# Edge MLP moved from quadrant-tiled matmuls to whole-array block-diagonal matmuls, with a new layout for the radial features, the first-layer weight and the MLP's SBUF and PSUM buffers

A Trainium2 kernel in raw Bass, reviewed for correctness before it was run.

## The reference

~~~python
import numpy as np
import jax
import jax.numpy as jnp
def _softmax(x, axis=-1):
    return jax.nn.softmax(x, axis=axis)
def _gelu(x):
    return jax.nn.gelu(x, approximate=True)
def _silu(x):
    return jax.nn.silu(x)
def _sigmoid(x):
    return jax.nn.sigmoid(x)
def _layernorm(x, axis=-1, eps=1e-05):
    m = jnp.mean(x, axis=axis, keepdims=True)
    v = jnp.var(x, axis=axis, keepdims=True)
    return (x - m) / jnp.sqrt(v + eps)
def _scatter_add(tgt, idx, src, axis=0):
    return tgt.at[idx].add(src)
def _segment_sum(src, seg, n):
    return jax.ops.segment_sum(src, seg, n)
kernel_name = 'mk_gnn_resnorm_d1_gnn_r8_10d2af'
def setup_inputs(seed: int=0):
    np.random.seed(seed)
    _w = jnp.asarray
    def _rec_inputs():
        import jax
        import jax.numpy as jnp
        _gk = jax.random.key(seed)
        x = -0.0003713 + 1 * jax.random.normal(jax.random.fold_in(_gk, 1), (6250, 256), jnp.float32)
        _s = jax.random.randint(jax.random.fold_in(_gk, 2), (100000,), 0, 6250, jnp.int32)
        _d = jax.random.randint(jax.random.fold_in(_gk, 3), (100000,), 0, 6250, jnp.int32)
        _loop = jnp.arange(6250, dtype=jnp.int32)
        src = jnp.concatenate([_s, _d, _loop])
        dst = jnp.concatenate([_d, _s, _loop])
        _o = jnp.argsort(dst, stable=True)
        src = src[_o]
        dst = dst[_o]
        edge_attr_16 = -0.000153872 + 1.00011 * jax.random.normal(jax.random.fold_in(_gk, 11), (206250, 16), jnp.float32)
        edge_attr_4 = 0.0007022 + 0.999661 * jax.random.normal(jax.random.fold_in(_gk, 12), (206250, 4), jnp.float32)
        return (x, src, dst, edge_attr_16, edge_attr_4)
    x, src, dst, edge_attr_16, edge_attr_4 = _rec_inputs()
    def _L0_gnn_setup():
        import jax, jax.numpy as jnp
        import numpy as np
        N, E, C, R, HID = (6250, 62500, 64, 16, 64)
        key = jax.random.key(seed)
        ks = jax.random.split(key, 24)
        g = lambda k, shape, s=1.0: jax.random.normal(k, shape, dtype=jnp.float32) * s
        cs = C ** (-0.5)
        inp = {'h': g(ks[0], (N, 4 * C)), 'edge_index': jax.random.randint(ks[1], (2, E), 0, N), 'edge_sh': g(ks[2], (E, 4)), 'edge_rbf': g(ks[3], (E, R)), 'W_up0': g(ks[4], (C, C), cs), 'W_up1': g(ks[5], (C, C), cs), 'M1': g(ks[6], (R, HID), R ** (-0.5)), 'M2': g(ks[7], (HID, HID), HID ** (-0.5)), 'M3': g(ks[8], (HID, HID), HID ** (-0.5)), 'M4': g(ks[9], (HID, 4 * C), HID ** (-0.5)), 'W_lin0': g(ks[10], (C, C), cs), 'W_lin1': g(ks[11], (C, C), cs), 'Wsc0': g(ks[12], (C, C), cs), 'Wsc1': g(ks[13], (C, C), cs), 'Wc0': g(ks[14], (C, 5)), 'Wc1': g(ks[15], (C, 4)), 'WB0': g(ks[16], (C, C), cs), 'WB1': g(ks[17], (C, C), cs), 'gamma0': jnp.ones((C,), jnp.float32), 'beta0': jnp.zeros((C,), jnp.float32), 'gamma1': jnp.ones((C,), jnp.float32)}
        return inp
    _L0_gnn_all = _L0_gnn_setup()
    _L0_gnn_in = {k: v for k, v in _L0_gnn_all.items() if k in ('W_up0', 'W_up1', 'M1', 'M2', 'M3', 'M4', 'W_lin0', 'W_lin1', 'Wsc0', 'Wsc1', 'Wc0', 'Wc1', 'WB0', 'WB1', 'gamma0', 'beta0', 'gamma1')}
    del _L0_gnn_all
    return {'x': x, 'src': src, 'dst': dst, 'edge_attr_16': edge_attr_16, 'edge_attr_4': edge_attr_4, 'L0_gnn_W_up0': _L0_gnn_in['W_up0'], 'L0_gnn_W_up1': _L0_gnn_in['W_up1'], 'L0_gnn_M1': _L0_gnn_in['M1'], 'L0_gnn_M2': _L0_gnn_in['M2'], 'L0_gnn_M3': _L0_gnn_in['M3'], 'L0_gnn_M4': _L0_gnn_in['M4'], 'L0_gnn_W_lin0': _L0_gnn_in['W_lin0'], 'L0_gnn_W_lin1': _L0_gnn_in['W_lin1'], 'L0_gnn_Wsc0': _L0_gnn_in['Wsc0'], 'L0_gnn_Wsc1': _L0_gnn_in['Wsc1'], 'L0_gnn_Wc0': _L0_gnn_in['Wc0'], 'L0_gnn_Wc1': _L0_gnn_in['Wc1'], 'L0_gnn_WB0': _L0_gnn_in['WB0'], 'L0_gnn_WB1': _L0_gnn_in['WB1'], 'L0_gnn_gamma0': _L0_gnn_in['gamma0'], 'L0_gnn_beta0': _L0_gnn_in['beta0'], 'L0_gnn_gamma1': _L0_gnn_in['gamma1']}
def reference(x, src, dst, edge_attr_16, edge_attr_4, L0_gnn_W_up0, L0_gnn_W_up1, L0_gnn_M1, L0_gnn_M2, L0_gnn_M3, L0_gnn_M4, L0_gnn_W_lin0, L0_gnn_W_lin1, L0_gnn_Wsc0, L0_gnn_Wsc1, L0_gnn_Wc0, L0_gnn_Wc1, L0_gnn_WB0, L0_gnn_WB1, L0_gnn_gamma0, L0_gnn_beta0, L0_gnn_gamma1):
    import jax
    import jax.numpy as jnp
    def _L0_gnn_ref(h, edge_index, edge_sh, edge_rbf, W_up0, W_up1, M1, M2, M3, M4, W_lin0, W_lin1, Wsc0, Wsc1, Wc0, Wc1, WB0, WB1, gamma0, beta0, gamma1):
        import jax, jax.numpy as jnp
        import numpy as np
        N, E, C, R, HID = (6250, 62500, 64, 16, 64)
        n = h.shape[0]
        h0 = h[:, :C]
        h1 = h[:, C:].reshape(n, C, 3)
        up0 = h0 @ W_up0
        up1 = jnp.einsum('ncx,cd->ndx', h1, W_up1)
        r = jax.nn.silu(edge_rbf @ M1)
        r = jax.nn.silu(r @ M2)
        r = jax.nn.silu(r @ M3)
        tpw = (r @ M4).reshape(-1, 4, C)
        snd, rcv = (edge_index[0], edge_index[1])
        x0 = up0[snd]
        x1 = up1[snd]
        sh0 = edge_sh[:, 0]
        sh1 = edge_sh[:, 1:]
        inv3 = 1.0 / jnp.sqrt(jnp.float32(3.0))
        m0e = tpw[:, 0] * x0 * sh0[:, None] + tpw[:, 3] * jnp.einsum('ecx,ex->ec', x1, sh1) * inv3
        m1e = tpw[:, 1][:, :, None] * x0[:, :, None] * sh1[:, None, :] + tpw[:, 2][:, :, None] * x1 * sh0[:, None, None]
        msg0 = jax.ops.segment_sum(m0e, rcv, num_segments=n)
        msg1 = jax.ops.segment_sum(m1e, rcv, num_segments=n)
        A0 = msg0 @ W_lin0
        A1 = jnp.einsum('ncx,cd->ndx', msg1, W_lin1)
        sc0 = h0 @ Wsc0
        sc1 = jnp.einsum('ncx,cd->ndx', h1, Wsc1)
        vv = jnp.sum(A1 * A1, -1)
        B0 = Wc0[:, 0] * A0 + Wc0[:, 1] * A0 * A0 + Wc0[:, 2] * vv + Wc0[:, 3] * A0 ** 3 + Wc0[:, 4] * A0 * vv
        B1 = (Wc1[:, 0] + Wc1[:, 1] * A0 + Wc1[:, 2] * A0 * A0 + Wc1[:, 3] * vv)[..., None] * A1
        o0 = B0 @ WB0 + sc0
        o1 = jnp.einsum('ncx,cd->ndx', B1, WB1) + sc1
        eps = jnp.float32(1e-05)
        mu = jnp.mean(o0, 0)
        xc = o0 - mu
        var = jnp.mean(xc * xc, 0)
        n0 = xc * jax.lax.rsqrt(var + eps) * gamma0 + beta0
        nrm1 = jnp.mean(jnp.sum(o1 * o1, -1) / 3.0, 0)
        n1 = o1 * (jax.lax.rsqrt(nrm1 + eps) * gamma1)[None, :, None]
        return jnp.concatenate([n0, n1.reshape(n, 3 * C)], -1)
    edge_index = jnp.stack([src, dst])
    x = _layernorm(x + _L0_gnn_ref(x, edge_index, edge_attr_4, edge_attr_16, L0_gnn_W_up0, L0_gnn_W_up1, L0_gnn_M1, L0_gnn_M2, L0_gnn_M3, L0_gnn_M4, L0_gnn_W_lin0, L0_gnn_W_lin1, L0_gnn_Wsc0, L0_gnn_Wsc1, L0_gnn_Wc0, L0_gnn_Wc1, L0_gnn_WB0, L0_gnn_WB1, L0_gnn_gamma0, L0_gnn_beta0, L0_gnn_gamma1), axis=-1)
    return x
_drawn_inputs = setup_inputs
def setup_inputs(seed=0):
    import zlib
    import numpy as np
    out = dict(_drawn_inputs(seed))
    spreads = {'L0_gnn_gamma0': (1.0, 0.2), 'L0_gnn_beta0': (0.0, 0.1), 'L0_gnn_gamma1': (1.0, 0.2)}
    factors = {'L0_gnn_Wsc0': 3.198}
    for name, (base, spread) in spreads.items():
        noise = np.random.default_rng([zlib.crc32(name.encode()), seed]).standard_normal(out[name].shape)
        drawn = base * np.exp(spread * noise) if base else spread * noise
        out[name] = jnp.asarray(drawn.astype(out[name].dtype))
    for name, factor in factors.items():
        out[name] = (out[name] * factor).astype(out[name].dtype)
    return out
~~~

## The kernel before

This version passed the check below.

Parts that the change does not touch are left out, as marked.

~~~python
from contextlib import ExitStack
import concourse.bass as bass
from concourse import mybir
P = 128
C = 64
COMP = 4
F = COMP * C
R = 16
N = 6250
E = 206250
G = 4
U = 4
W = 32
SETCOLS = G // 2 * P
GROUPS = -(-E // (U * G * P)) * U
USED = -(-E // (G * P))
LAST_I = GROUPS // U - 1
TILES = GROUPS * G
HALF = -(-N // (2 * P)) * P
NODES = 2 * HALF
CH = 200
CHUNKS = HALF // CH
UPT = 5
XRING = 4
OUTRING = 3
UPCHUNKS = NODES // (UPT * P)
NTILES = HALF // P
RING = 5
ACCW = NODES + W
EPS = 1e-5
TBLOCK = 101
assert USED - LAST_I * U == 3 and HALF % CH == 0 and NTILES % RING == 0 and CHUNKS % 2 == 0 and UPCHUNKS % 2 == 0 and GROUPS % TBLOCK == 0
LAST_FULL = (N - HALF) // P
LAST_ROWS = N - HALF - LAST_FULL * P
UP_A, UP_B, M2D, M3D, WB0D, WB1D, SC0D, SC1D, LIN0_LO, LIN1_LO, LIN1_HI = range(11)
f32 = mybir.dt.float32
f32r = mybir.dt.float32r
i32 = mybir.dt.int32
u32 = mybir.dt.uint32
ALU = mybir.AluOpType
ACT = mybir.ActivationFunctionType
X = mybir.AxisListType.X
# ... lines 43 to 50 left out
SCHEDULE = (
    ((0, 0, 0), (1, 0, 1), (0, 1, 2), (1, 1, 3), (0, 2, 2), (1, 2, 3), (0, 3, 2), (1, 3, 3)),
    ((2, 0, 0), (3, 0, 1), (2, 1, 2), (3, 1, 3),
     (2, 3, 0), (3, 3, 1), (2, 2, 2), (3, 2, 3)),
)
STARTS = SCHEDULE[0][:4]
STOPS = SCHEDULE[1][-4:]
def build(nc, x_pairs, x_sets, src, dst, sh, rbf, w, out):
    up_table = nc.dram_tensor("up_table", (NODES, F), f32, kind="Internal").ap()
    with ExitStack() as whole:
        def sb(name, shape, dt=f32, ctx=whole):
            return ctx.enter_context(nc.sbuf_tensor(name, shape, dt))
        def sem(name):
            return whole.enter_context(nc.semaphore(name))
        wts = sb("wts", [P, 11, P])
        m1v = sb("m1v", [P, G, C])
        m4 = sb("m4", [P, F])
        wc0 = sb("wc0", [P, 5])
        wc1 = sb("wc1", [P, 4])
        gamma0 = sb("gamma0", [P, 1])
        beta0 = sb("beta0", [P, 1])
        gamma1 = sb("gamma1", [P, 1])
        ident = sb("ident", [P, P])
        pair = sb("pair", [P, P])
        eps = sb("eps", [P, 1])
        fold = sb("fold", [P, W])
        acc = sb("acc", [P, 2, ACCW])
        x_all = sb("x_all", [P, COMP, HALF])
        with ExitStack() as edges:
            src_all = sb("src_all", [P, TILES], u32, edges)
            rel = sb("rel", [P, TILES], f32, edges)
            sh_all = sb("sh_all", [P, TILES, COMP], f32, edges)
            start_row = sb("start_row", [1, GROUPS], i32, edges)
            passes = sb("passes", [1, 1], i32, edges)
            columns = sb("columns", [P, W], f32, edges)
            rbf_first = sb("rbf_first", [P, 2, P], f32, edges)
            sh_loaded = sem("sh_loaded")
            prepare(nc, w, x_pairs, src, dst, sh, rbf, rbf_first, wts, m1v, m4, wc0, wc1, gamma0, beta0, gamma1, ident, pair,
                    fold, eps, acc, up_table, src_all, rel, sh_all, start_row, passes, columns, sh_loaded, sem)
            edge_phase(nc, edges, rbf, rbf_first, x_sets, x_all, up_table, m1v, m4, wts, fold, acc, src_all, rel, sh_all,
                       start_row, passes, columns, sh_loaded, sem)
        with ExitStack() as nodes:
            node_phase(nc, nodes, x_all, wts, wc0, wc1, gamma0, beta0, gamma1, ident, pair, eps, acc, out, sem)
def prepare(nc, w, x_pairs, src, dst, sh, rbf, rbf_first, wts, m1v, m4, wc0, wc1, gamma0, beta0, gamma1, ident, pair, fold, eps,
            acc, up_table, src_all, rel, sh_all, start_row, passes, columns, sh_loaded, sem):
    up_cleared = sem("up_weights_cleared")
    cleared = sem("weights_cleared")
    zeroed = sem("constants_zeroed")
    made = sem("constants_made")
    iota_made = sem("iota_made")
    up_weights = sem("up_weights_loaded")
    weights = sem("weights_loaded")
    scaled = sem("m4_scaled")
    x_loaded = [sem(f"x_loaded{b}") for b in range(XRING)]
    stored = [sem(f"up_stored{b}") for b in range(OUTRING)]
    product = sem("up_product")
# ... lines 107 to 110 left out
    transposed = sem("window_transposed")
    blocks = GROUPS // TBLOCK
    lo, hi = slice(0, C), slice(C, 2 * C)
    LOWEST, SPREAD, HIGHEST = 2, 4, 8
    with ExitStack() as ctx:
        def sb(name, shape, dt=f32):
            return ctx.enter_context(nc.sbuf_tensor(name, shape, dt))
# ... lines 118 to 120 left out
        iota_i = sb("iota_i", [P, W], i32)
        low = sb("low", [P, GROUPS])
        low_t = sb("low_t", [TBLOCK, blocks])
        low_b = sb("low_b", [TBLOCK, blocks, P])
        start = sb("start", [P, GROUPS])
        high = sb("high", [P, 1])
        high_1 = sb("high_1", [1, 1])
        high_i = sb("high_i", [1, 2], i32)
        up_ps = ctx.enter_context(nc.psum_tensor("up_ps", [P, 2, UPT + 1, F], f32))
        window_ps = ctx.enter_context(nc.psum_tensor("window_ps", [P, 2, 512], f32))
        rows = up_table.rearrange("(p n) f -> p n f", p=P)
        block = ctx.enter_context(nc.Block())
        @block.sync
        def _(sp):
            def load(c):
                if c >= XRING:
                    sp.wait_ge(product, c - XRING + 1)
                sp.dma_start(xin[:, c % XRING], x_pairs[:, c]).then_inc(x_loaded[c % XRING], 16)
            sp.wait_ge(up_cleared, 1)
            for tile, a, b in ((UP_A, "W_up0", "W_up1"), (UP_B, "W_up1", "W_up1")):
                sp.dma_start(wts[lo, tile, lo], w[a]).then_inc(up_weights, 16)
                sp.dma_start(wts[hi, tile, hi], w[b]).then_inc(up_weights, 16)
            load(0)
            sp.dma_start(dst_i[:, :], dst).then_inc(dst_loaded, 16)
            for c in range(1, UPCHUNKS):
                load(c)
            sp.dma_start(src_all[:, :], src).then_inc(src_loaded, 16)
            for g in range(2):
                sp.dma_start(rbf_first[:, g, :], rbf[g]).then_inc(src_loaded, 16)
            sp.wait_ge(src_loaded, 48)
        @block.tensor
        def _(pe):
            def multiply(c):
# ... lines 154 to 156 left out
                for t in range(UPT):
                    nc.tensor.matmul(up_ps[:, c % 2, t, 0:P], xin[:, c % XRING, 0, t * P:(t + 1) * P],
                                     wts[:, UP_A, :], start=True, stop=True)
                    last = nc.tensor.matmul(up_ps[:, c % 2, t, P:2 * P], xin[:, c % XRING, 1, t * P:(t + 1) * P],
                                            wts[:, UP_B, :], start=True, stop=True)
                last.then_inc(product, 1)
            pe.wait_ge(up_weights, 64)
            for c in range(2):
# ... lines 165 to 167 left out
            for k in range(blocks):
                last = nc.tensor.transpose(window_ps[0:TBLOCK, 0, k * P:(k + 1) * P],
                                           low[:, k * TBLOCK:(k + 1) * TBLOCK], ident[:, :])
            last.then_inc(transposed, 1)
            for c in range(2, 4):
                multiply(c)
            pe.wait_ge(done, SPREAD)
            for k in range(blocks):
                last = nc.tensor.matmul(window_ps[:, 1, k * TBLOCK:(k + 1) * TBLOCK], low_b[:, k, :],
                                        ident[0:TBLOCK, 0:TBLOCK], start=True, stop=True)
            last.then_inc(transposed, 1)
            for c in range(4, UPCHUNKS):
                multiply(c)
            pe.wait_ge(done, HIGHEST)
            nc.tensor.transpose(window_ps[0:1, 0, 0:P], high[:, 0:1], ident[:, :]).then_inc(transposed, 1)
        @block.scalar
        def _(act):
            for c in range(UPCHUNKS):
# ... lines 186 to 190 left out
                act.dma_start(rows[:, c * UPT:(c + 1) * UPT, :], up_out[:, c % OUTRING]).then_inc(stored[c % OUTRING], 16)
            act.dma_start(sh_all[:, :, :], sh).then_inc(sh_loaded, 16)
            for b in range(OUTRING):
                act.wait_ge(stored[b], 16 * -(-(UPCHUNKS - b) // OUTRING))
        @block.gpsimd
        def _(pool):
            nc.gpsimd.iota(iota_i[:, :], pattern=[[1, W]], base=0, channel_multiplier=0).then_inc(iota_made, 1)
            nc.gpsimd.memset(ident[:, :], 0.0).then_inc(zeroed, 1)
            nc.gpsimd.memset(pair[:, :], 0.0).then_inc(zeroed, 1)
            nc.gpsimd.memset(fold[:, :], 0.0).then_inc(zeroed, 1)
            pool.wait_ge(zeroed, 3)
            nc.gpsimd.affine_select(out=ident[:, :], in_=ident[:, :], compare_op=ALU.not_equal, fill=1.0,
                                    base=0, pattern=[[-1, P]], channel_multiplier=1).then_inc(made, 1)
            pool.wait_ge(cleared, 2)
            def put(dst, src):
                pool.dma_start(dst, src).then_inc(weights, 16)
            put(m4[lo, :], w["M4"])
            put(m4[hi, :], w["M4"])
            for r in range(2):
                for j in range(G):
                    put(m1v[r * C + j * R:r * C + (j + 1) * R, j, :], w["M1"])
            for tile, name in ((M2D, "M2"), (M3D, "M3"), (WB0D, "WB0"), (WB1D, "WB1"), (SC0D, "Wsc0"),
                               (SC1D, "Wsc1")):
                put(wts[lo, tile, lo], w[name])
                put(wts[hi, tile, hi], w[name])
            put(wts[lo, LIN0_LO, lo], w["W_lin0"])
            put(wts[lo, LIN1_LO, lo], w["W_lin1"])
            put(wts[hi, LIN1_HI, lo], w["W_lin1"])
            for half in (lo, hi):
                put(wc0[half, :], w["Wc0"])
                put(wc1[half, :], w["Wc1"])
                for column, name in ((gamma0, "gamma0"), (beta0, "beta0"), (gamma1, "gamma1")):
                    put(column[half, :], w[name].rearrange("(c a) -> c a", a=1))
            for n, shift in enumerate((0, C, -C)):
                nc.gpsimd.affine_select(out=pair[:, :], in_=pair[:, :], compare_op=ALU.not_equal, fill=1.0,
                                        base=shift, pattern=[[-1, P]], channel_multiplier=1).then_inc(made, 1)
                pool.wait_ge(made, n + 2)
            for n in range(P // W):
                nc.gpsimd.affine_select(out=fold[:, :], in_=fold[:, :], compare_op=ALU.not_equal, fill=1.0,
                                        base=-W * n, pattern=[[-1, W]], channel_multiplier=1).then_inc(made, 1)
                pool.wait_ge(made, n + 5)
        @block.vector
        def _(dve):
            count = [0]
            def step(ins):
                count[0] += 1
                ins.then_inc(done, 1)
                dve.wait_ge(done, count[0])
            nc.vector.memset(wts[:, UP_A:UP_B + 1, :], 0.0).then_inc(up_cleared, 1)
            nc.vector.memset(wts[:, UP_B + 1:, :], 0.0).then_inc(cleared, 1)
            nc.vector.memset(m1v[:, :, :], 0.0).then_inc(cleared, 1)
            nc.vector.memset(eps[:, :], EPS)
            dve.wait_ge(iota_made, 1)
            nc.vector.tensor_copy(columns[:, :], iota_i[:, :])
            dve.wait_ge(dst_loaded, 16)
            step(nc.vector.tensor_copy(rel[:, :], dst_i[:, :]))
            step(nc.vector.tensor_reduce(low[:, :], rel[:, :].rearrange("p (g t) -> p g t", t=G), X, ALU.min))
            assert count[0] == LOWEST
            dve.wait_ge(transposed, 1)
            step(nc.vector.tensor_reduce(low_t[:, :],
                                         window_ps[0:TBLOCK, 0, :].rearrange("g (k p) -> g k p", p=P), X, ALU.min))
            step(nc.vector.tensor_copy(low_b[:, :, :], low_t[:, :].unsqueeze(2).broadcast_to([TBLOCK, blocks, P])))
            assert count[0] == SPREAD
            nc.vector.memset(acc[:, :, :], 0.0)
            dve.wait_ge(transposed, 2)
            step(nc.vector.tensor_copy(start[:, :], window_ps[:, 1, 0:GROUPS]))
            step(nc.vector.tensor_copy(start_row[:, :], start[0:1, :]))
            rel3 = rel[:, :].rearrange("p (g t) -> p g t", t=G)
            step(nc.vector.tensor_tensor(rel3, rel3, start[:, :].unsqueeze(2).broadcast_to([P, GROUPS, G]),
                                         ALU.subtract))
            step(nc.vector.tensor_reduce(high[:, :], rel[:, :], X, ALU.max))
            assert count[0] == HIGHEST
            dve.wait_ge(weights, 16 * 35)
            nc.vector.tensor_scalar(m4[:, 3 * C:4 * C], m4[:, 3 * C:4 * C], 3.0 ** -0.5, None,
                                    ALU.mult).then_inc(scaled, 1)
            dve.wait_ge(transposed, 3)
            step(nc.vector.tensor_reduce(high_1[:, :], window_ps[0:1, 0, 0:P], X, ALU.max))
            step(nc.vector.tensor_copy(high_i[:, 0:1], high_1[:, :]))
            step(nc.vector.tensor_scalar(high_i[:, 1:2], high_i[:, 0:1], W.bit_length() - 1, None,
                                         ALU.arith_shift_right))
            step(nc.vector.tensor_scalar(passes[:, :], high_i[:, 1:2], 1.0, None, ALU.add))
def edge_phase(nc, ctx, rbf, rbf_first, x_sets, x_all, up_table, m1v, m4, wts, fold, acc, src_all, rel, sh_all, start_row,
               passes, columns, sh_loaded, sem):
    def sb(name, shape, dt=f32):
        return ctx.enter_context(nc.sbuf_tensor(name, shape, dt))
    idx = sb("idx", [P, U, G], u32)
    rbf_t = sb("rbf_t", [P, 2, P])
    hid = sb("hid", [P, 2, 2, SETCOLS])
    r3 = sb("r3", [P, 2, 2, SETCOLS])
    xg = sb("xg", [P, U, G, F])
    prod = sb("prod", [P, 2, G, 8, C])
    shot = sb("shot", [P, U, G, COMP, W])
    quarters = sb("quarters", [P, 2, F])
    mlp_ps = ctx.enter_context(nc.psum_tensor("mlp_ps", [P, 2, 512], f32))
    radial_ps = ctx.enter_context(nc.psum_tensor("radial_ps", [P, 2, G, F], f32))
    sum_ps = ctx.enter_context(nc.psum_tensor("sum_ps", [P, 512], f32))
    shared_ps = ctx.enter_context(nc.psum_tensor("shared_ps", [P, 512], f32))
    folded_ps = shared_ps[:, 0:2 * W].rearrange("p (h w) -> p h w", h=2)
    onehot_ps = shared_ps[:, P:P + G * W].rearrange("p (t w) -> p t w", t=G)
    columns_ps = shared_ps[:, 2 * P:2 * P + W]
    rbf_loaded = [sem(f"rbf_loaded{q}") for q in range(2)]
    gathered = [sem(f"gathered{b}") for b in range(U)]
    idx_staged = sem("idx_staged")
    gather_gate = sem("gather_gate")
    tile_gate = sem("tile_gate")
    x_all_loaded = sem("x_all_loaded")
    mlp_product = sem("mlp_product")
    mlp_active = sem("mlp_active")
    radial_ready = sem("radial_ready")
    columns_made = sem("columns_made")
# ... lines 301 to 306 left out
    added = sem("added")
    per_pass = [*rbf_loaded, x_all_loaded, idx_staged, gather_gate, tile_gate, mlp_product, mlp_active, radial_ready, columns_made,
                onehot_made, shot_made, prod_ready, summed, moved, folded, added]
    n_passes = nc.values_load(passes[0:1, 0:1], min_val=1, max_val=N // W + 1)
    with nc.Fori(0, n_passes) as k:
        earlier = k * (16 * G * (GROUPS // U))
        with nc.Block() as block:
            @block.sync
            def _(sp):
                def load(i, q):
                    if not first(i, 2):
                        sp.wait_ge(mlp_product, (i - 1) * 6 + q * 3 + 1)
                    sp.dma_start(rbf_t[:, q, :], rbf[bass.ds(i * 2 + q, 1), :, :].rearrange("a r c -> r (a c)"))\
                      .then_inc(rbf_loaded[q], 16)
                for q in range(2):
# ... lines 322 to 326 left out
                for k in range(COMP):
                    sp.dma_start(x_all[:, k, :], x_sets[:, k, :]).then_inc(x_all_loaded, 16)
                    with sp.Fori(cuts[k + 1], cuts[k + 2]) as i:
                        for q in range(2):
                            load(i, q)
                sp.wait_ge(x_all_loaded, 16 * COMP)
            @block.scalar
            def _(act):
                def stage(i, b):
                    nc.scalar.copy(idx[:, b, :], src_all[:, bass.ds((i * U + b) * G, G)]).then_inc(idx_staged, 1)
                def restage(i, b):
                    act.wait_ge(gathered[b], earlier + (i + 1) * (16 * G))
                    stage(i + 1, b)
                def hidden(i, q, layer):
                    act.wait_ge(mlp_product, i * 6 + q * 3 + layer + 1)
                    o = hid[:, layer] if layer < 2 else r3[:, q]
                    nc.scalar.activation(o, mlp_ps[:, :, 0:SETCOLS], ACT.Silu).then_inc(mlp_active, 1)
                def move(i, b):
                    g = i * U + b
                    act.wait_ge(summed, g + 1)
                    if not first(g, 2):
                        act.wait_ge(folded, g - 1)
                    nc.scalar.activation(quarters[:, b % 2, :], sum_ps[:, 0:F], ACT.Identity)\
                      .then_inc(moved, 1)
                def step(i, q, to_hide=True, to_stage=True):
                    g = i * U + 2 * q
                    ahead = (i, 1) if q == 0 else (i + 1, 0)
                    if to_hide:
                        hidden(*ahead, 0)
# ... lines 356 to 380 left out
            def _(pool):
                def gather(b):
                    for t in range(G):
                        nc.gpsimd.indirect_dma_start(
                            out=xg[:, b, t, :], out_offset=None, in_=up_table[:, :],
                            in_offset=bass.IndirectOffsetOnAxis(ap=idx[:, b, t:t + 1], axis=0))\
                          .then_inc(gathered[b], 16)
                def regather(i, b):
                    pool.wait_ge(prod_ready, i * U + b - U + 1)
                    pool.wait_ge(idx_staged, i * U + b + 1)
                    pool.sem_inc(gather_gate, 1)
                    gather(b)
                for b in range(U):
# ... lines 394 to 401 left out
            def _(dve):
                def onehots(i, b):
# ... lines 404 to 406 left out
                    nc.vector.tensor_tensor(
                        onehot_ps, columns_ps.unsqueeze(1).broadcast_to([P, G, W]),
                        rel[:, bass.ds(g * G, G)].unsqueeze(2).broadcast_to([P, G, W]), ALU.is_equal)\
                      .then_inc(onehot_made, 1)
                def harmonics(i, b):
# ... lines 412 to 415 left out
                    nc.vector.tensor_tensor(
                        shot[:, b, :, :, :], onehot_ps.unsqueeze(2).broadcast_to([P, G, COMP, W]),
                        sh_all[:, bass.ds(g * G, G), :].unsqueeze(3).broadcast_to([P, G, COMP, W]), ALU.mult)\
                      .then_inc(shot_made, 1)
                def products(i, b):
# ... lines 421 to 436 left out
                def add(i, b):
# ... lines 438 to 440 left out
                    if not first(g):
                        dve.wait_ge(added, g)
                    window = acc[:, :, bass.ds(start, W)]
                    nc.vector.tensor_tensor(window, folded_ps, window, ALU.add).then_inc(added, 1)
                def step(i, b, ahead=True):
                    if not first(i * U + b, 2):
                        add(*preceding(i, b, 2))
# ... lines 448 to 463 left out
                for g in range(USED - 2, USED):
                    add(LAST_I, g - LAST_I * U)
            @block.tensor
            def _(pe):
                lo, hi = slice(0, C), slice(C, 2 * C)
                halves = (lo, hi)
                def layer(i, q, n):
                    if n == 0:
                        if not first(i):
                            pe.wait_ge(rbf_loaded[q], i * 16)
                        if not (first(i) and q == 0):
                            pe.wait_ge(mlp_active, i * 6 + q * 3)
                        pe.sem_inc(tile_gate, 1)
                        data = (rbf_first if first(i) else rbf_t)[:, q, :]
                        for n in range(2):
                            for c in range(2):
                                for r in range(2):
                                    last = nc.tensor.matmul(mlp_ps[halves[c], r, n * P:(n + 1) * P],
                                                            m1v[halves[r], 2 * c + n, :], data[halves[r], :],
                                                            start=True, stop=True)
                    else:
                        pe.wait_ge(mlp_active, i * 6 + q * 3 + n)
                        pe.sem_inc(tile_gate, 1)
                        for a in range(2):
                            for b in range(2):
                                last = nc.tensor.matmul(mlp_ps[halves[b], a, 0:SETCOLS],
                                                        wts[halves[a], M2D + n - 1, halves[a]],
                                                        hid[halves[a], n - 1, b, :], start=True, stop=True)
                    last.then_inc(mlp_product, 1)
                def radial(i, b):
                    g = i * U + b
                    q, r = divmod(b, 2)
                    pe.wait_ge(mlp_active, i * 6 + q * 3 + 3)
                    if not first(g, 2):
                        pe.wait_ge(prod_ready, g - 1)
                    pe.sem_inc(tile_gate, 1)
                    for n in range(2):
                        for c in range(2):
                            last = nc.tensor.matmul(radial_ps[:, b % 2, 2 * c + n, :],
                                                    r3[halves[c], q, r, n * P:(n + 1) * P], m4[halves[c], :],
                                                    start=True, stop=True)
                    last.then_inc(radial_ready, 1)
                def segment_sum(i, b):
                    g = i * U + b
                    pe.wait_ge(prod_ready, g + 1)
                    for part in range(2):
                        for tile, harmonic, quarter in SCHEDULE[part]:
                            o = sum_ps[quarter * W:(quarter + 1) * W, 0:F]
                            terms = prod[:, b % 2, tile]
                            if harmonic == 0:
                                terms = terms[:, 0:4, :]
                            else:
                                o = o.rearrange("n (s c) -> n s c", c=C)[:, 0:harmonic + 1:harmonic, :]
                                terms = terms[:, 4 + harmonic:3:-harmonic, :]
                            last = nc.tensor.matmul(o, shot[:, b, tile, harmonic, :], terms,
                                                    start=(tile, harmonic, quarter) in STARTS,
                                                    stop=(tile, harmonic, quarter) in STOPS, skip_group_check=True)
                    last.then_inc(summed, 1)
                def folding(i, b):
                    g = i * U + b
# ... lines 524 to 528 left out
                    for h in range(2):
                        last = nc.tensor.matmul(folded_ps[:, h, :], quarters[:, b % 2, h * P:(h + 1) * P],
                                                fold[:, :], start=True, stop=True)
                    last.then_inc(folded, 1)
                def step(i, q, ahead=True, odd=True):
                    b = 2 * q
                    g = i * U + b
# ... lines 536 to 563 left out
        with nc.Block() as block:
            @block.vector
            def _(dve):
                nc.vector.tensor_scalar(rel[:, :], rel[:, :], float(-W), None, ALU.add)
                nc.vector.tensor_scalar(start_row[:, :], start_row[:, :], float(W), float(N), ALU.add, ALU.min)
def node_phase(nc, ctx, x_all, wts, wc0, wc1, gamma0, beta0, gamma1, ident, pair, eps, acc, out, sem):
    def sb(name, shape, dt=f32):
        return ctx.enter_context(nc.sbuf_tensor(name, shape, dt))
# ... lines 572 to 574 left out
    stat = sb("stat", [P, 12])
    dense_phase(nc, wts, wc0, wc1, x_all, o_all, sums, acc, sem)
    norm_scales(nc, gamma0, beta0, gamma1, pair, eps, o_all, sums, tot, stat, sem)
    finish(nc, x_all, o_all, stat, ident, eps, out, sem)
def dense_phase(nc, wts, wc0, wc1, x_all, o_all, sums, acc, sem):
    a_ready = sem("a_ready")
# ... lines 581 to 586 left out
    with ExitStack() as ctx:
        def sb(name, shape):
            return ctx.enter_context(nc.sbuf_tensor(name, shape, f32))
# ... lines 590 to 595 left out
        a_ps = ctx.enter_context(nc.psum_tensor("a_ps", [P, 2, COMP, 256], f32))
        o_ps = ctx.enter_context(nc.psum_tensor("o_ps", [P, 2, COMP, 256], f32))
        block = ctx.enter_context(nc.Block())
        @block.tensor
        def _(pe):
            def linear(i, b):
# ... lines 602 to 604 left out
                for k in range(COMP):
                    wide = (LIN0_LO, LIN1_HI, LIN1_LO, LIN1_HI)[k]
                    for s in range(2):
                        node = j * CH + s * HALF
                        last = nc.tensor.matmul(a_ps[s * C:(s + 1) * C, b, k, 0:CH], wts[:, wide, 0:C],
                                                acc[:, k // 2, node:node + CH], start=True, stop=True)
                last.then_inc(a_ready, 1)
            def outputs(i, b):
                j = i * 2 + b
# ... lines 614 to 616 left out
                for k in range(COMP):
                    nc.tensor.matmul(o_ps[:, b, k, 0:CH], wts[:, SC1D if k else SC0D, :],
                                     x_all[:, k, bass.ds(j * CH, CH)], start=True, stop=False)
                    last = nc.tensor.matmul(o_ps[:, b, k, 0:CH], wts[:, WB1D if k else WB0D, :],
                                            basis[:, b, k, :], start=False, stop=True)
                last.then_inc(o_ready, 1)
            for b in range(2):
                linear(0, b)
# ... lines 625 to 630 left out
        def _(act):
            def read(i, b):
# ... lines 633 to 637 left out
                for n, wc in enumerate((wc0, wc1)):
                    last = nc.scalar.activation(line[:, b, n, :], a_ps[:, b, 0, 0:CH], ACT.Identity,
                                                bias=wc[:, 0:1], scale=wc[:, 1:2])
                last.then_inc(lines, 1)
            def move(i, b):
                j = i * 2 + b
# ... lines 644 to 695 left out
def norm_scales(nc, gamma0, beta0, gamma1, pair, eps, o_all, sums, tot, stat, sem):
# ... lines 697 to 699 left out
    with ExitStack() as ctx:
        part = ctx.enter_context(nc.sbuf_tensor("part", [P, 4], f32))
        junk = ctx.enter_context(nc.sbuf_tensor("square_junk", [P, HALF], f32))
        ps = ctx.enter_context(nc.psum_tensor("scale_ps", [P, 512], f32))
# ... lines 704 to 725 left out
        def _(pe):
            pe.wait_ge(dve_step, 2)
            nc.tensor.matmul(ps[:, 0:2], pair[:, :], part[:, 0:2], start=True, stop=True).then_inc(pe_step, 1)
            pe.wait_ge(act_step, 2)
            pe.wait_ge(dve_step, 4)
            nc.tensor.matmul(ps[:, 2:3], pair[:, :], part[:, 2:3], start=True, stop=True).then_inc(pe_step, 1)
        @block.scalar
        def _(act):
# ... lines 734 to 740 left out
def finish(nc, x_all, o_all, stat, ident, eps, out, sem):
# ... lines 742 to 754 left out
    with ExitStack() as ctx:
        y = ctx.enter_context(nc.sbuf_tensor("y", [P, RING, COMP, P], f32))
        st = ctx.enter_context(nc.sbuf_tensor("st", [P, RING, 2, 6], f32))
        mv = ctx.enter_context(nc.sbuf_tensor("mv", [P, RING, 2, 2], f32))
        root = ctx.enter_context(nc.sbuf_tensor("root", [P, RING, 2], f32))
        rstd = ctx.enter_context(nc.sbuf_tensor("rstd", [P, RING, 2], f32))
        shift = ctx.enter_context(nc.sbuf_tensor("shift", [P, RING, 2], f32))
        res = ctx.enter_context(nc.sbuf_tensor("res", [P, RING, 2, F], f32))
        y_ps = ctx.enter_context(nc.psum_tensor("y_ps", [P, RING, 2, F], f32))
        block = ctx.enter_context(nc.Block())
        @block.vector
        def _(dve):
# ... lines 767 to 774 left out
            def statistics(i, b):
                dve.wait_ge(y_turned, i * RING + b + 1)
                for s in range(2):
                    last = nc.vector.bn_stats(st[:, b, s, :], y_ps[:, b, s, :])
                last.then_inc(ln_stats, 1)
            def moments(i, b):
                dve.wait_ge(ln_stats, i * RING + b + 1)
                dve.sem_inc(ln_gate, 1)
                for s in range(2):
                    last = nc.vector.bn_aggr(mv[:, b, s, :], st[:, b, s, :])
                last.then_inc(ln_moments, 1)
            def inverses(i, b):
                dve.wait_ge(ln_root, i * RING + b + 1)
                nc.vector.reciprocal(rstd[:, b, :], root[:, b, :]).then_inc(ln_inverse, 1)
            def shifts(i, b):
                dve.wait_ge(ln_inverse, i * RING + b + 1)
                nc.vector.scalar_tensor_tensor(shift[:, b, :], mv[:, b, :, 0], -1.0, rstd[:, b, :],
                                               ALU.mult, ALU.mult).then_inc(ln_scales, 1)
            def step(i, b, ahead=True):
                statistics(i, b)
                if not first(i * RING + b):
# ... lines 796 to 813 left out
        def _(pool):
            def scalars(i, b):
                g = i * RING + b
                pool.wait_ge(y0_scaled, g + 1)
                nc.gpsimd.tensor_tensor(y[:, b, 0, :], y[:, b, 0, :], x_all[:, 0, bass.ds(g * P, P)],
                                        ALU.add).then_inc(y0_made, 1)
            for b in range(RING):
# ... lines 821 to 825 left out
        def _(act):
# ... lines 827 to 833 left out
            def square_root(i, b):
                act.wait_ge(ln_moments, i * RING + b + 1)
                nc.scalar.activation(root[:, b, :], mv[:, b, :, 1], ACT.Sqrt, bias=eps[:, :]).then_inc(ln_root, 1)
            def results(i, b):
                g = i * RING + b
# ... lines 839 to 841 left out
                for s in range(2):
                    last = nc.scalar.activation(res[:, b, s, :], y_ps[:, b, s, :], ACT.Identity,
                                                bias=shift[:, b, s:s + 1], scale=rstd[:, b, s:s + 1])
                last.then_inc(res_made, 1)
            def step(i, b, ahead=True):
                if ahead:
                    scale(*step_at(i, b, 3, RING))
# ... lines 849 to 860 left out
            results(last_i, RING - 1)
        @block.tensor
        def _(pe):
            def step(i, b):
# ... lines 865 to 870 left out
                for k in range(COMP):
                    last = nc.tensor.transpose(vector[:, k - 1] if k else y_ps[:, b, :, 0:C], y[:, b, k, :],
                                               ident[:, :])
                last.then_inc(y_turned, 1)
            for b in range(RING):
                step(0, b)
# ... lines 877 to 896 left out
def kernel(x, src, dst, edge_attr_16, edge_attr_4, **weights):
    import numpy as np
    import concourse.bacc as bacc
    from concourse.bass_utils import run_bass_kernel_spmd
    x, src, dst, edge_attr_16, edge_attr_4 = (np.asarray(a) for a in (x, src, dst, edge_attr_16, edge_attr_4))
    xp = np.zeros((NODES, F), x.dtype)
    xp[:N] = x
    comps = np.concatenate([xp[:, None, :C], xp[:, C:].reshape(NODES, C, 3).transpose(0, 2, 1)], 1)
    x_pairs = np.ascontiguousarray(comps.reshape(P, UPCHUNKS, UPT, 2, 2 * C).transpose(4, 1, 3, 2, 0)
                                   .reshape(P, UPCHUNKS, 2, UPT * P))
    x_sets = np.ascontiguousarray(comps.reshape(2, HALF, COMP, C).transpose(0, 3, 2, 1).reshape(P, COMP, HALF))
    def padded(a, fill):
        b = np.full((TILES * P, *a.shape[1:]), fill, a.dtype)
        b[:E] = a
        return b
    arrays = {
        "x_pairs": x_pairs,
        "x_sets": x_sets,
        "src": np.ascontiguousarray(padded(src, 0).reshape(TILES, P).T).view(np.uint32),
        "dst": np.ascontiguousarray(padded(dst, N).reshape(TILES, P).T),
        "sh": np.ascontiguousarray(padded(edge_attr_4, 0).reshape(TILES, P, COMP).transpose(1, 0, 2)),
        "rbf": np.ascontiguousarray(padded(edge_attr_16, 0).reshape(GROUPS // 2, 2 * G, P, R)
                                    .transpose(0, 1, 3, 2).reshape(GROUPS // 2, P, P)),
    }
    for name, a in weights.items():
        arrays[name.removeprefix("L0_gnn_")] = np.ascontiguousarray(a)
    nc = bacc.Bacc("TRN2", target_bir_lowering=False, num_devices=1)
    args = {name: nc.dram_tensor(f"in_{name}", a.shape, mybir.dt.from_np(a.dtype), kind="ExternalInput").ap()
            for name, a in arrays.items()}
    out = nc.dram_tensor("out", (N, F), f32, kind="ExternalOutput").ap()
    edge = {name: args.pop(name) for name in ("x_pairs", "x_sets", "src", "dst", "sh", "rbf")}
    build(nc, **edge, w=args, out=out)
    result = run_bass_kernel_spmd(nc, [{f"in_{name}": a for name, a in arrays.items()}], core_ids=[0])
    return result.results[0]["out"]
~~~

## The change

Each of the three hidden layers of the radial MLP becomes one matmul over 512 columns instead of four or eight small tiled ones. The first layer multiplies a 32-row block-diagonal `m1d` by radial features that the host has laid out as two 16-row halves. The later layers use the full 128x128 block-diagonal tiles that `wts` already holds. The MLP accumulator shrinks to one PSUM bank, and fewer PE instructions and gates are issued per group pair.

~~~diff
--- before.py
+++ after.py
@@ -11,8 +11,9 @@
 G = 4
 U = 4
 W = 32
 SETCOLS = G // 2 * P
+PAIRCOLS = 2 * SETCOLS
 GROUPS = -(-E // (U * G * P)) * U
 USED = -(-E // (G * P))
 LAST_I = GROUPS // U - 1
 TILES = GROUPS * G
@@ -62,9 +63,9 @@
             return ctx.enter_context(nc.sbuf_tensor(name, shape, dt))
         def sem(name):
             return whole.enter_context(nc.semaphore(name))
         wts = sb("wts", [P, 11, P])
-        m1v = sb("m1v", [P, G, C])
+        m1d = sb("m1d", [2 * R, P])
         m4 = sb("m4", [P, F])
         wc0 = sb("wc0", [P, 5])
         wc1 = sb("wc1", [P, 4])
         gamma0 = sb("gamma0", [P, 1])
@@ -82,17 +83,17 @@
             sh_all = sb("sh_all", [P, TILES, COMP], f32, edges)
             start_row = sb("start_row", [1, GROUPS], i32, edges)
             passes = sb("passes", [1, 1], i32, edges)
             columns = sb("columns", [P, W], f32, edges)
-            rbf_first = sb("rbf_first", [P, 2, P], f32, edges)
+            rbf_first = sb("rbf_first", [2 * R, 2, PAIRCOLS], f32, edges)
             sh_loaded = sem("sh_loaded")
-            prepare(nc, w, x_pairs, src, dst, sh, rbf, rbf_first, wts, m1v, m4, wc0, wc1, gamma0, beta0, gamma1, ident, pair,
+            prepare(nc, w, x_pairs, src, dst, sh, rbf, rbf_first, wts, m1d, m4, wc0, wc1, gamma0, beta0, gamma1, ident, pair,
                     fold, eps, acc, up_table, src_all, rel, sh_all, start_row, passes, columns, sh_loaded, sem)
-            edge_phase(nc, edges, rbf, rbf_first, x_sets, x_all, up_table, m1v, m4, wts, fold, acc, src_all, rel, sh_all,
+            edge_phase(nc, edges, rbf, rbf_first, x_sets, x_all, up_table, m1d, m4, wts, fold, acc, src_all, rel, sh_all,
                        start_row, passes, columns, sh_loaded, sem)
         with ExitStack() as nodes:
             node_phase(nc, nodes, x_all, wts, wc0, wc1, gamma0, beta0, gamma1, ident, pair, eps, acc, out, sem)
-def prepare(nc, w, x_pairs, src, dst, sh, rbf, rbf_first, wts, m1v, m4, wc0, wc1, gamma0, beta0, gamma1, ident, pair, fold, eps,
+def prepare(nc, w, x_pairs, src, dst, sh, rbf, rbf_first, wts, m1d, m4, wc0, wc1, gamma0, beta0, gamma1, ident, pair, fold, eps,
             acc, up_table, src_all, rel, sh_all, start_row, passes, columns, sh_loaded, sem):
     up_cleared = sem("up_weights_cleared")
     cleared = sem("weights_cleared")
     zeroed = sem("constants_zeroed")
@@ -206,10 +207,9 @@
                 pool.dma_start(dst, src).then_inc(weights, 16)
             put(m4[lo, :], w["M4"])
             put(m4[hi, :], w["M4"])
             for r in range(2):
-                for j in range(G):
-                    put(m1v[r * C + j * R:r * C + (j + 1) * R, j, :], w["M1"])
+                put(m1d[r * R:(r + 1) * R, r * C:(r + 1) * C], w["M1"])
             for tile, name in ((M2D, "M2"), (M3D, "M3"), (WB0D, "WB0"), (WB1D, "WB1"), (SC0D, "Wsc0"),
                                (SC1D, "Wsc1")):
                 put(wts[lo, tile, lo], w[name])
                 put(wts[hi, tile, hi], w[name])
@@ -237,9 +237,9 @@
                 ins.then_inc(done, 1)
                 dve.wait_ge(done, count[0])
             nc.vector.memset(wts[:, UP_A:UP_B + 1, :], 0.0).then_inc(up_cleared, 1)
             nc.vector.memset(wts[:, UP_B + 1:, :], 0.0).then_inc(cleared, 1)
-            nc.vector.memset(m1v[:, :, :], 0.0).then_inc(cleared, 1)
+            nc.vector.memset(m1d[:, :], 0.0).then_inc(cleared, 1)
             nc.vector.memset(eps[:, :], EPS)
             dve.wait_ge(iota_made, 1)
             nc.vector.tensor_copy(columns[:, :], iota_i[:, :])
             dve.wait_ge(dst_loaded, 16)
@@ -259,30 +259,30 @@
             step(nc.vector.tensor_tensor(rel3, rel3, start[:, :].unsqueeze(2).broadcast_to([P, GROUPS, G]),
                                          ALU.subtract))
             step(nc.vector.tensor_reduce(high[:, :], rel[:, :], X, ALU.max))
             assert count[0] == HIGHEST
-            dve.wait_ge(weights, 16 * 35)
+            dve.wait_ge(weights, 16 * 29)
             nc.vector.tensor_scalar(m4[:, 3 * C:4 * C], m4[:, 3 * C:4 * C], 3.0 ** -0.5, None,
                                     ALU.mult).then_inc(scaled, 1)
             dve.wait_ge(transposed, 3)
             step(nc.vector.tensor_reduce(high_1[:, :], window_ps[0:1, 0, 0:P], X, ALU.max))
             step(nc.vector.tensor_copy(high_i[:, 0:1], high_1[:, :]))
             step(nc.vector.tensor_scalar(high_i[:, 1:2], high_i[:, 0:1], W.bit_length() - 1, None,
                                          ALU.arith_shift_right))
             step(nc.vector.tensor_scalar(passes[:, :], high_i[:, 1:2], 1.0, None, ALU.add))
-def edge_phase(nc, ctx, rbf, rbf_first, x_sets, x_all, up_table, m1v, m4, wts, fold, acc, src_all, rel, sh_all, start_row,
+def edge_phase(nc, ctx, rbf, rbf_first, x_sets, x_all, up_table, m1d, m4, wts, fold, acc, src_all, rel, sh_all, start_row,
                passes, columns, sh_loaded, sem):
     def sb(name, shape, dt=f32):
         return ctx.enter_context(nc.sbuf_tensor(name, shape, dt))
     idx = sb("idx", [P, U, G], u32)
-    rbf_t = sb("rbf_t", [P, 2, P])
-    hid = sb("hid", [P, 2, 2, SETCOLS])
-    r3 = sb("r3", [P, 2, 2, SETCOLS])
+    rbf_t = sb("rbf_t", [2 * R, 2, PAIRCOLS])
+    hid = sb("hid", [P, 2, PAIRCOLS])
+    r3 = sb("r3", [P, 2, PAIRCOLS])
     xg = sb("xg", [P, U, G, F])
     prod = sb("prod", [P, 2, G, 8, C])
     shot = sb("shot", [P, U, G, COMP, W])
     quarters = sb("quarters", [P, 2, F])
-    mlp_ps = ctx.enter_context(nc.psum_tensor("mlp_ps", [P, 2, 512], f32))
+    mlp_ps = ctx.enter_context(nc.psum_tensor("mlp_ps", [P, PAIRCOLS], f32))
     radial_ps = ctx.enter_context(nc.psum_tensor("radial_ps", [P, 2, G, F], f32))
     sum_ps = ctx.enter_context(nc.psum_tensor("sum_ps", [P, 512], f32))
     shared_ps = ctx.enter_context(nc.psum_tensor("shared_ps", [P, 512], f32))
     folded_ps = shared_ps[:, 0:2 * W].rearrange("p (h w) -> p h w", h=2)
@@ -339,9 +339,9 @@
                     stage(i + 1, b)
                 def hidden(i, q, layer):
                     act.wait_ge(mlp_product, i * 6 + q * 3 + layer + 1)
                     o = hid[:, layer] if layer < 2 else r3[:, q]
-                    nc.scalar.activation(o, mlp_ps[:, :, 0:SETCOLS], ACT.Silu).then_inc(mlp_active, 1)
+                    nc.scalar.activation(o, mlp_ps[:, :], ACT.Silu).then_inc(mlp_active, 1)
                 def move(i, b):
                     g = i * U + b
                     act.wait_ge(summed, g + 1)
                     if not first(g, 2):
@@ -474,22 +474,12 @@
                         if not (first(i) and q == 0):
                             pe.wait_ge(mlp_active, i * 6 + q * 3)
                         pe.sem_inc(tile_gate, 1)
                         data = (rbf_first if first(i) else rbf_t)[:, q, :]
-                        for n in range(2):
-                            for c in range(2):
-                                for r in range(2):
-                                    last = nc.tensor.matmul(mlp_ps[halves[c], r, n * P:(n + 1) * P],
-                                                            m1v[halves[r], 2 * c + n, :], data[halves[r], :],
-                                                            start=True, stop=True)
+                        last = nc.tensor.matmul(mlp_ps[:, :], m1d[:, :], data, start=True, stop=True)
                     else:
                         pe.wait_ge(mlp_active, i * 6 + q * 3 + n)
-                        pe.sem_inc(tile_gate, 1)
-                        for a in range(2):
-                            for b in range(2):
-                                last = nc.tensor.matmul(mlp_ps[halves[b], a, 0:SETCOLS],
-                                                        wts[halves[a], M2D + n - 1, halves[a]],
-                                                        hid[halves[a], n - 1, b, :], start=True, stop=True)
+                        last = nc.tensor.matmul(mlp_ps[:, :], wts[:, M2D + n - 1, :], hid[:, n - 1, :], start=True, stop=True)
                     last.then_inc(mlp_product, 1)
                 def radial(i, b):
                     g = i * U + b
                     q, r = divmod(b, 2)
@@ -499,9 +489,9 @@
                     pe.sem_inc(tile_gate, 1)
                     for n in range(2):
                         for c in range(2):
                             last = nc.tensor.matmul(radial_ps[:, b % 2, 2 * c + n, :],
-                                                    r3[halves[c], q, r, n * P:(n + 1) * P], m4[halves[c], :],
+                                                    r3[halves[c], q, r * SETCOLS + n * P:r * SETCOLS + (n + 1) * P], m4[halves[c], :],
                                                     start=True, stop=True)
                     last.then_inc(radial_ready, 1)
                 def segment_sum(i, b):
                     g = i * U + b
@@ -914,10 +904,10 @@
         "x_sets": x_sets,
         "src": np.ascontiguousarray(padded(src, 0).reshape(TILES, P).T).view(np.uint32),
         "dst": np.ascontiguousarray(padded(dst, N).reshape(TILES, P).T),
         "sh": np.ascontiguousarray(padded(edge_attr_4, 0).reshape(TILES, P, COMP).transpose(1, 0, 2)),
-        "rbf": np.ascontiguousarray(padded(edge_attr_16, 0).reshape(GROUPS // 2, 2 * G, P, R)
-                                    .transpose(0, 1, 3, 2).reshape(GROUPS // 2, P, P)),
+        "rbf": np.ascontiguousarray(padded(edge_attr_16, 0).reshape(GROUPS // 2, 2, 2, G // 2, P, R)
+                                    .transpose(0, 2, 5, 1, 3, 4).reshape(GROUPS // 2, 2 * R, PAIRCOLS)),
     }
     for name, a in weights.items():
         arrays[name.removeprefix("L0_gnn_")] = np.ascontiguousarray(a)
     nc = bacc.Bacc("TRN2", target_bir_lowering=False, num_devices=1)
~~~

## The check

The check is the build for the chip, then a run in the instruction-level simulator with its race detector on. The run must end, and the outputs must be finite and agree with the reference within bounds. The ways it can end:

A. it passes
B. a data race: two accesses to the same memory (SBUF, PSUM or DRAM) that nothing orders, a PSUM bank conflict among them
C. a semaphore race: a wait that different increments can meet, or an increment or clear that is not ordered with a wait and can change what the wait sees
D. deadlock or hang: instructions wait on each other for ever, whether the build finds the cycle, the simulator stops, or the run times out
E. NaN or inf turns up in an output or on the way
F. wrong values: finite, but they differ from the reference by more than the check allows
G. a read of memory that was never written or still holds another tile's data, or an access out of bounds
H. the build refuses the kernel: no space, an operand or instruction that the hardware rules do not allow, or a check of the builder such as low-precision accumulation
I. the chip stops the program with an error

## The review, before the run

**Layout of the radial features.** The host splits the eight tiles of a pair as (r, c, n) and transposes with `(0, 2, 5, 1, 3, 4)`. Row is therefore c\*16+R and column is r\*256+n\*128+p. `m1d[r * R:(r + 1) * R, r * C:(r + 1) * C]` is block diagonal, so half c lands on partitions c\*64 onward. Group r, tile 2c+n then sits at partition half c, columns r\*256+n\*128. That is what `r3[halves[c], q, r * SETCOLS + n * P:...]` reads into `radial_ps[..., 2 * c + n, :]`, the same mapping as before. Sizes agree: 202\*8\*128 = 206848 = TILES\*P.

**Zero blocks.** Layers 1 and 2 now read all of `wts[:, M2D + n - 1, :]`. Its off-diagonal blocks come from the memset of `wts[:, UP_B + 1:, :]`, and M2D is index 2, so they are covered. `m1d` is cleared in full, and the weight DMAs stay behind `pool.wait_ge(cleared, 2)`. `hid` is written on all 128 partitions and 512 columns, so no unwritten byte meets a zero weight.

**Weight count.** M4 gives 2, M1 gives 2, the six diagonal pairs 12, the linear weights 3 and the column constants 10. The sum is 29, which matches `dve.wait_ge(weights, 16 * 29)`.

**`mlp_ps`.** PE writes it and ACT reads it. `mlp_product` still rises three times per (i, q). `hidden` waits for `i * 6 + q * 3 + layer + 1`. Layer 0 waits for `mlp_active` at `i * 6 + q * 3`, and later layers at that value plus n. PE and ACT therefore never share the bank. A 512-column fp32 output is exactly 2 KiB, one bank. PSUM use is 1+4+1+1 = 7 banks, down from 8. `radial_ps` still starts on a bank boundary.

**`hid` and `r3` reuse.** The next write of `hid[:, 0]` waits for a later layer 0 product, whose count includes the layer 1 that read it. `r3[:, q]` is rewritten after layer 2 of the same q in the next trip. That matmul follows the earlier `radial` in PE order and now spans every row group.

**Removed `pe.sem_inc(tile_gate, 1)`.** No shown line waits on `tile_gate`. The gate served groups of row-tiled matmuls, where a wait tied to the first one might not hold one on other rows. Layers 1 and 2 are now single full-row matmuls with one wait each, and their stationary operand is constant. `radial`, which still uses row halves and takes `r3` as stationary, keeps its gate. `segment_sum` already uses an ungated register-valued wait.

**`rbf_t`.** The load waits for the layer 0 product of the previous trip in the same q, which is now the only reader. The DMA shape is [32, 512] on both sides. `rbf_first` covers i = 0 with pairs 0 and 1.

**Matmul rules.** Layer 0 has K=32 at partition 0 for both operands, M=128 and N=512. The later layers are 128x128 by 512. These respect the limits in the Trainium skill's "TensorE: Matmul & The Clock Gate".

**SBUF space, the place that deserves the least trust.** `rbf_first` and `rbf_t` each grow from 1 KiB to 4 KiB per partition, since 32-row tensors still reserve bytes on every partition. The lifelong tensors take about 111168 B, of which `acc` is 51456, `x_all` 51200 and `wts` 5632. The edge-scope tensors take 44656 B, of which `sh_all` is 25856. `edge_phase` takes 55360 B. The sum is about 211184 B, with small tensors padded to 32 B.

The Trainium skill's "SBUF — State Buffer" gives roughly 208 KiB usable, or 212992 B. About 1.8 KB is left, enough for a few small builder constants. All `sb` lines in `build` and `edge_phase` are visible. The six lines left out among the semaphores match the six names that `per_pass` still needs. The `prepare` scope comes to about 203.7 KB, inferring the three hidden buffers from their uses.

**Numerics.** The products are the same with exact zeros added.

Chances: A 0.89, B 0.03, C 0.01, D 0.01, E 0.01, F 0.01, G 0.01, H 0.03, I 0.00.

Forecast: A

## The result

The version passed the check. It also gave the right result on a Trainium2 chip.

## Which parts matter

Each of these was run through the same check:

- the change without its part at lines 284 to 343 (from `mlp_ps = ctx.enter_context(nc.psum_tensor("mlp_ps", [P, 2, 512], f32))`) of the kernel before: was refused by the build ("AssertionError: matmul output free dimension mismatch: expected 512 (rhs free dimension), but got 1024 /   line 91, in build: edge_phase(nc, edges, rbf, rbf_first, x_sets, x_all, up_table, m1d, m4, wts, fold, acc, src_all, rel, sh_all, /   line 466, in edge_phase: @block.tensor")

## Why

The check passed and the chip gave the right result. The run with a part left out settles only one of the points below. The rest is read from the code.

**PSUM shape (settled by a run).** With lines 284 to 343 left as before, `mlp_ps` stays `[P, 2, 512]`. The build then refuses the kernel: "expected 512 (rhs free dimension), but got 1024". The new matmuls write `mlp_ps[:, :]`, so that slice must be exactly the 512 columns of `data` or `hid`. The new tensor `[P, PAIRCOLS]` is 512 fp32 columns, one 2 KiB bank. With the slice written as `mlp_ps[:, :]`, declaration and matmuls have to change together.

**Layout.** The host splits a pair's eight tiles as (r, c, n) and transposes with `(0, 2, 5, 1, 3, 4)`. Row c\*16+R and column r\*256+n\*128+p hold tile 2c+n of group r. `m1d[r * R:(r + 1) * R, r * C:(r + 1) * C]` sends half c to partitions c\*64 onward. `radial` reads `r3[halves[c], q, r * SETCOLS + n * P:r * SETCOLS + (n + 1) * P]` for tile `2 * c + n`, so all three agree. Exchanging r and c on the host would give tiles 2 and 3 of the first group the features of tiles 0 and 1 of the second, and the reverse: finite but wrong values (not run).

**Zero blocks.** The later layers now contract over all 128 rows of `wts[:, M2D + n - 1, :]`. `nc.vector.memset(wts[:, UP_B + 1:, :], 0.0)` and `nc.vector.memset(m1d[:, :], 0.0)` clear the off-diagonal blocks. `pool.wait_ge(cleared, 2)` holds the weight DMAs behind both. Without the clear of `m1d`, and with that wait lowered to 1 to match, layer 0 would read bytes that were never written; with the wait left at 2, GpSimd would wait for ever (neither was run).

**Weight count.** The calls of `put` are 2 for M4, 2 for M1, 12 for the diagonal pairs, 3 for the linear weights and 10 for the columns: 29 in all. That matches `dve.wait_ge(weights, 16 * 29)`. In code order the `put` calls stand in the GpSimd block, before the DVE block that waits on them. With 35 kept, DVE would wait for 560 while the GpSimd DMAs supply only 464, and `passes`, written further down in DVE's code, would never be made: a hang (not run).

**Order on `mlp_ps` and `hid`.** One `mlp_product` increment per layer remains. ACT waits for `i * 6 + q * 3 + layer + 1`. PE waits on `mlp_active` for `i * 6 + q * 3` before layer 0 and for that plus n before layers 1 and 2. PE and ACT therefore alternate on the bank. A next `hid[:, 0]` write waits on a product count that already includes the layer that read the old one.

**Features.** The reload of `rbf_t` waits for `(i - 1) * 6 + q * 3 + 1`. That is the layer 0 product of the trip before, the only reader.

**Space.** `rbf_first` and `rbf_t` go from 1024 to 4096 bytes per partition each, and the first-layer weight falls from 1024 to 512. The visible tensors live in the edge phase, the lifelong ones included, come to about 211184 bytes against about 212992 usable, so roughly 1.8 KB remains. The accepted build shows that the whole fits.

**Not settled.** No run isolates the dropped `pe.sem_inc(tile_gate, 1)` of layers 1 and 2. No shown line waits on `tile_gate`, and both layers are single matmuls behind one wait. The runs show that the complete change passes without these gates, not what the gates did before.

## On a chip

The chip run of this version gave the right result, so a wrong value there, one thing a simulator pass leaves open, is answered for the inputs that were run. Nothing shown says how many chip runs were made or how fast they were, so the case against an ordering fault that appears only in some runs rests on the race detector and the waits in the code, not on the chip result.

## The review in hindsight

The forecast was right. The deciding step was to follow one edge tile through host transpose, `m1d`, `r3` and `radial_ps`, which closed the wrong-values case. Adding the `put` calls to 29 closed the hang that a stale count would cause. The refused build turns on the shape of the output slice, 1024 columns against the 512 of the rhs; the review's remark that a 512-column output is exactly one bank is a separate, also correct, point.

Naming SBUF space as the least trusted place was sound, because the change adds 5632 bytes in all and leaves about 1.8 KB. The sum there is correct for the lines shown.

One argument is thinner than the rest. "That matmul follows the earlier `radial` in PE order" is stated for `r3[:, q]`, but the calls that set that order are in PE's `step`, which is left out. No shown wait of ACT on `radial_ready` covers it. The statement fits the unchanged order of a version that passed, and the result agrees with it, but the printed lines alone do not prove it.

## What to carry to other kernels

When small tiled matmuls are merged into one block-diagonal matmul, follow one tile from the host layout through weight, hidden buffer and last reader, and check that every off-diagonal block is cleared before the weight DMAs. Change the PSUM tensor with the matmul: the output slice must have the rhs column count and fit one bank, and the build refused 1024 against 512 here. Recount the DMA increments against the wait whenever the number of weight loads changes. Add up SBUF per partition again when a 128-row tensor becomes a shorter and wider one.
